# Shortening the life of the "misc" PSUM tiles in routing, block planning and the q/k projection, and moving projection, value and output steps within the attention loop

A Trainium2 kernel in Tile, reviewed for correctness before it was run.

## The reference

~~~python
import numpy as np
import jax
import jax.numpy as jnp
def _softmax(x, axis=-1):
    return jax.nn.softmax(x, axis=axis)
def _gelu(x):
    return jax.nn.gelu(x, approximate=True)
def _silu(x):
    return jax.nn.silu(x)
def _sigmoid(x):
    return jax.nn.sigmoid(x)
def _layernorm(x, axis=-1, eps=1e-05):
    m = jnp.mean(x, axis=axis, keepdims=True)
    v = jnp.var(x, axis=axis, keepdims=True)
    return (x - m) / jnp.sqrt(v + eps)
def _scatter_add(tgt, idx, src, axis=0):
    return tgt.at[idx].add(src)
def _segment_sum(src, seg, n):
    return jax.ops.segment_sum(src, seg, n)
kernel_name = 'mk_prb_d1_jaxref_r8_fd708a'
def setup_inputs(seed: int=0):
    np.random.seed(seed)
    _w = jnp.asarray
    def _L0_attn_setup():
        import jax, jax.numpy as jnp
        import numpy as np
        N_HEADS = 16
        LOCAL_WINDOW = 64
        ROPE_BASE = 10000.0
        def _rotate_half(x):
            x1 = x[..., 0::2]
            x2 = x[..., 1::2]
            return jnp.stack((-x2, x1), axis=-1).reshape(x.shape)
        def _rope_cache(T, hd, dtype):
            half = hd // 2
            inv_freq = 1.0 / ROPE_BASE ** (jnp.arange(half, dtype=dtype) / half)
            t = jnp.arange(T, dtype=dtype)
            freqs = t[:, None] * inv_freq[None, :]
            cos = jnp.repeat(jnp.cos(freqs), 2, axis=-1)
            sin = jnp.repeat(jnp.sin(freqs), 2, axis=-1)
            return (cos, sin)
        key = jax.random.key(seed)
        k1, k2, k3, k4 = jax.random.split(key, 4)
        B, T, C = (2, 256, 128)
        x = jax.random.normal(k1, (B, T, C), dtype=jnp.float32)
        Wqkv = jax.random.normal(k2, (3 * C, C), dtype=jnp.float32) * 0.02
        Wproj = jax.random.normal(k3, (C, C), dtype=jnp.float32) * 0.02
        bproj = jax.random.normal(k4, (C,), dtype=jnp.float32) * 0.02
        return {'x': x, 'Wqkv': Wqkv, 'Wproj': Wproj, 'bproj': bproj}
    _L0_attn_in = _L0_attn_setup()
    def _L0_ffn_setup():
        import jax, jax.numpy as jnp
        import numpy as np
        NUM_EXPERTS = 8
        TOP_K = 2
        D = 128
        H = 4 * D
        B, S = (4, 256)
        key = jax.random.key(seed)
        ks = jax.random.split(key, 8)
        s = 0.02
        return {'x': jax.random.normal(ks[0], (B, S, D), dtype=jnp.float32), 'gate_w': jax.random.normal(ks[1], (NUM_EXPERTS, D), dtype=jnp.float32) * s, 'gate_b': jnp.zeros((NUM_EXPERTS,), dtype=jnp.float32), 'w1': jax.random.normal(ks[2], (NUM_EXPERTS, D, H), dtype=jnp.float32) * s, 'b1': jnp.zeros((NUM_EXPERTS, H), dtype=jnp.float32), 'w2': jax.random.normal(ks[3], (NUM_EXPERTS, H, D), dtype=jnp.float32) * s, 'b2': jnp.zeros((NUM_EXPERTS, D), dtype=jnp.float32)}
    _L0_ffn_in = _L0_ffn_setup()
    _d = {'L0_attn_x': _L0_attn_in['x'], 'L0_attn_Wqkv': _L0_attn_in['Wqkv'], 'L0_attn_Wproj': _L0_attn_in['Wproj'], 'L0_attn_bproj': _L0_attn_in['bproj'], 'L0_ffn_gate_w': _L0_ffn_in['gate_w'], 'L0_ffn_gate_b': _L0_ffn_in['gate_b'], 'L0_ffn_w1': _L0_ffn_in['w1'], 'L0_ffn_b1': _L0_ffn_in['b1'], 'L0_ffn_w2': _L0_ffn_in['w2'], 'L0_ffn_b2': _L0_ffn_in['b2']}
    _x0 = _d['L0_attn_x']
    _d['L0_attn_x'] = jax.random.normal(jax.random.fold_in(jax.random.key(seed), 1), (32, 256, 128), dtype=_x0.dtype)
    del _x0
    return _d
def reference(L0_attn_x, L0_attn_Wqkv, L0_attn_Wproj, L0_attn_bproj, L0_ffn_gate_w, L0_ffn_gate_b, L0_ffn_w1, L0_ffn_b1, L0_ffn_w2, L0_ffn_b2):
    def _L0_attn_ref(x, Wqkv, Wproj, bproj):
        import jax, jax.numpy as jnp
        import numpy as np
        N_HEADS = 16
        LOCAL_WINDOW = 64
        ROPE_BASE = 10000.0
        def _rotate_half(x):
            x1 = x[..., 0::2]
            x2 = x[..., 1::2]
            return jnp.stack((-x2, x1), axis=-1).reshape(x.shape)
        def _rope_cache(T, hd, dtype):
            half = hd // 2
            inv_freq = 1.0 / ROPE_BASE ** (jnp.arange(half, dtype=dtype) / half)
            t = jnp.arange(T, dtype=dtype)
            freqs = t[:, None] * inv_freq[None, :]
            cos = jnp.repeat(jnp.cos(freqs), 2, axis=-1)
            sin = jnp.repeat(jnp.sin(freqs), 2, axis=-1)
            return (cos, sin)
        B, T, C = x.shape
        H = N_HEADS
        hd = C // H
        qkv = (x @ Wqkv.T).reshape(B, T, 3, H, hd).transpose(2, 0, 3, 1, 4)
        q, k, v = (qkv[0], qkv[1], qkv[2])
        cos, sin = _rope_cache(T, hd, x.dtype)
        cos = cos[None, None]
        sin = sin[None, None]
        q = q * cos + _rotate_half(q) * sin
        k = k * cos + _rotate_half(k) * sin
        scale = 1.0 / jnp.sqrt(jnp.asarray(hd, dtype=x.dtype))
        scores = jnp.einsum('bhqd,bhkd->bhqk', q, k) * scale
        i = jnp.arange(T)[:, None]
        j = jnp.arange(T)[None, :]
        allow = (j <= i) & (jnp.abs(i - j) <= LOCAL_WINDOW)
        scores = jnp.where(allow[None, None], scores, jnp.asarray(-jnp.inf, dtype=x.dtype))
        attn = jax.nn.softmax(scores, axis=-1)
        y = jnp.einsum('bhqk,bhkd->bhqd', attn, v)
        y = y.transpose(0, 2, 1, 3).reshape(B, T, C)
        return y @ Wproj.T + bproj
    def _L0_ffn_ref(x, gate_w, gate_b, w1, b1, w2, b2):
        import jax, jax.numpy as jnp
        import numpy as np
        NUM_EXPERTS = 8
        TOP_K = 2
        D = 128
        H = 4 * D
        B, S = (4, 256)
        orig_shape = x.shape
        xf = x.reshape(-1, orig_shape[-1])
        gates = xf @ gate_w.T + gate_b
        weights, indices = jax.lax.top_k(gates, TOP_K)
        weights = jax.nn.softmax(weights, axis=-1)
        out = jnp.zeros_like(xf)
        for e in range(NUM_EXPERTS):
            w_e = jnp.sum(weights * (indices == e), axis=-1, keepdims=True)
            h = jax.nn.gelu(xf @ w1[e] + b1[e], approximate=False)
            out = out + w_e * (h @ w2[e] + b2[e])
        return out.reshape(orig_shape)
    x = L0_attn_x
    xn = _layernorm(x, axis=-1)
    x = x + _L0_attn_ref(xn, L0_attn_Wqkv, L0_attn_Wproj, L0_attn_bproj) + _L0_ffn_ref(xn, L0_ffn_gate_w, L0_ffn_gate_b, L0_ffn_w1, L0_ffn_b1, L0_ffn_w2, L0_ffn_b2)
    return x
_drawn_inputs = setup_inputs
def setup_inputs(seed=0):
    import zlib
    import numpy as np
    out = dict(_drawn_inputs(seed))
    spreads = {'L0_ffn_gate_b': (0.0, 0.1), 'L0_ffn_b1': (0.0, 0.48), 'L0_ffn_b2': (0.0, 0.1)}
    factors = {'L0_attn_Wqkv': 6.39, 'L0_attn_Wproj': 6.27, 'L0_attn_bproj': 2.773}
    for name, (base, spread) in spreads.items():
        noise = np.random.default_rng([zlib.crc32(name.encode()), seed]).standard_normal(out[name].shape)
        drawn = base * np.exp(spread * noise) if base else spread * noise
        out[name] = jnp.asarray(drawn.astype(out[name].dtype))
    for name, factor in factors.items():
        out[name] = (out[name] * factor).astype(out[name].dtype)
    return out
~~~

## The kernel before

This version deadlocked:

~~~text
DeadlockException: Deadlock detected!
Tile pb_3697 (needed by I-3703, InstMatmult from kernel.py::349) is waiting for a slot of tag 'misc' of pool 'ps_m' (bufs=2); all of that tag's slots are held by pf_3645, pk8_3685.
If the tiles on a line above must be live at the same time, raise bufs= for their tag or give some of them another tag.
  line 938, in kernel: with _tile.TileContext(nc) as tc:
~~~

~~~python
import math
from contextlib import ExitStack
import numpy as np
import concourse.bass as bass
import concourse.tile as tile
from concourse import mybir
from concourse.masks import make_identity
from concourse._compat import with_exitstack
F32 = mybir.dt.float32
I32 = mybir.dt.int32
BF16 = mybir.dt.bfloat16
AF = mybir.ActivationFunctionType
ALU = mybir.AluOpType
AX = mybir.AxisListType
PSUM = bass.MemoryType.PSUM
P = 128
NH = 16
HD = 8
WIN = 64
T = 256
NE = 8
EPS = 1e-5
ROPE_BASE = 10000.0
NEG = -1.0e30
TB = 512
NT = TB // P
BT = 256
NB = 71
ER = 8192 + BT
NG = 4
HB = 64
NR = HB + 12
C_MQ = 0
C_MK = 256
C_PICK = 448
C_COS = 704
C_SIN = 960
C_PRE = 1216
C_TIE = 1344
C_NUM = 1352
C_BASE = 1360
C_RUN = C_BASE + NE
C_BLK = C_RUN + 17 * NE
C_ROW = C_BLK + NB
C_VOID = C_ROW + 128
C_ALL = C_VOID + 30
ROW = 129
def constants():
    f = np.float32
    c = np.zeros((P, C_ALL), f)
    p = np.arange(P)
    e = np.arange(NE)
    c[:, C_PRE : C_PRE + P] = p[:, None] < p[None, :]
    c[:, C_TIE : C_TIE + NE] = NE - e
    c[:, C_NUM : C_NUM + NE] = e
    c[:, C_BLK : C_BLK + NB] = np.arange(NB)
    c[:, C_ROW : C_ROW + 128] = p[:, None] + P * np.arange(128)[None, :]
    c[:, C_BASE : C_BASE + NE] = ER * e
    c[:, C_RUN : C_RUN + 17 * NE] = np.arange(17 * NE) % 17 > 0
    v = np.arange(30)[None, :]
    c[:, C_VOID : C_VOID + 30] = 2 * 8192 + BT * (v // 2) + 2 * p[:, None] + v % 2
    r = (p % HB)[:, None]
    k = np.arange(2 * HB)[None, :]
    ok = (k >= r) & (k <= r + WIN)
    c[:, C_MQ : C_MQ + 2 * HB] = np.where(ok & (k >= HB), f(0), f(NEG))
    c[:, C_MQ + 2 * HB : C_MQ + 4 * HB] = np.where(ok, f(0), f(NEG))
    q = np.arange(HB)[None, :]
    c[:, C_MK : C_MK + HB] = np.where(q >= r, f(0), f(NEG))
    c[:, C_MK + HB : C_MK + 2 * HB] = np.where(q <= r, f(0), f(NEG))
    c[:, C_MK + 2 * HB : C_MK + 3 * HB] = NEG
    for i in range(4):
        at = C_PICK + HB * i
        c[:HB, at : at + HB] = np.eye(HB, dtype=f)
        c[HB + 3 * i : HB + 3 * i + 3, at : at + HB] = 1
    half = HD // 2
    inv = f(1.0) / f(ROPE_BASE) ** (np.arange(half, dtype=f) / f(half))
    freq = np.arange(T, dtype=f)[None, :] * inv[p % 32 // 8][:, None]
    c[:, C_COS : C_COS + T] = np.cos(freq)
    c[:, C_SIN : C_SIN + T] = np.sin(freq) * np.where(p % 8 < 4, f(-1), f(1))[:, None]
    return c, np.zeros((P, 2 * P), f)
@with_exitstack
def tile_layer(
    ctx: ExitStack,
    tc: tile.TileContext,
    x: bass.AP,
    wqkv: bass.AP,
    wproj: bass.AP,
    bproj: bass.AP,
    gate_w: bass.AP,
    gate_b: bass.AP,
    w1: bass.AP,
    b1: bass.AP,
    w2: bass.AP,
    b2: bass.AP,
    cst: bass.AP,
    zero: bass.AP,
    out: bass.AP,
):
    nc = tc.nc
    B, _, D = x.shape
    H = w1.shape[2]
    NHC = H // P
    NU = B * T // TB
    NN = NU * NT
    GN = NN // NG
    NI = NB - 2 * B * T // BT
    xf = x.rearrange("b t d -> (b t) d")
    of = out.rearrange("b t d -> (b t) d")
    keep = ctx.enter_context(tc.tile_pool(name="keep", bufs=1))
    def kept(name, shape, dtype=F32):
        return keep.tile(shape, dtype, tag=name, name=name)
    EN = mybir.EngineType
    ctx.enter_context(
        tc.manual_schedule(engines={EN.PE, EN.DVE, EN.Activation, EN.SP, EN.Pool})
    )
    pools = ExitStack()
    def pool(name, bufs, **kw):
        return pools.enter_context(tc.tile_pool(name=name, bufs=bufs, **kw))
    fixed, work = pool("fixed", 1), pool("work", 2)
    ps_m, ps_s = pool("ps_m", 2, space=PSUM), pool("ps_s", 1, space=PSUM)
    ps_y = pool("ps_y", 2, space=PSUM)
    early = ExitStack()
    xnp = early.enter_context(tc.tile_pool(name="xnp", bufs=1))
    small = early.enter_context(tc.tile_pool(name="small", bufs=2))
    xns = [xnp.tile([P, NT, ROW], F32, tag=f"xn{u}", name=f"xn{u}") for u in range(NU)]
    raw = ExitStack()
    rawp = raw.enter_context(tc.tile_pool(name="raw", bufs=1))
    ident = kept("ident", [P, P])
    make_identity(nc, ident)
    c = kept("c", [P, C_ALL])
    wqkv_n = rawp.tile([P, 3, D], F32, tag="wqkv_n", name="wqkv_n")
    gw_n = rawp.tile([NE, D], F32, tag="gw_n", name="gw_n")
    wproj_n = rawp.tile([P, D], F32, tag="wproj_n", name="wproj_n")
    gb = kept("gb", [P, NE])
    b1_n = kept("b1_n", [NE, H])
    b2_n = rawp.tile([NE, D], F32, tag="b2_n", name="b2_n")
    bp_n = rawp.tile([NE, D], F32, tag="bp_n", name="bp_n")
    nc.scalar.dma_start(out=gw_n, in_=gate_w)
    nc.scalar.dma_start(out=gb, in_=gate_b.partition_broadcast(P))
    nc.scalar.dma_start(out=bp_n, in_=bproj.partition_broadcast(NE))
    nc.scalar.dma_start(out=b2_n, in_=b2)
    xs = []
    for u in range(NU):
        xu = kept(f"x{u}", [P, NT, D])
        nc.sync.dma_start(
            out=xu, in_=xf[u * TB : (u + 1) * TB, :].rearrange("(n p) d -> p n d", p=P)
        )
        if u == 0:
            nc.sync.dma_start(out=wqkv_n, in_=wqkv.rearrange("(t p) c -> p t c", p=P))
            nc.sync.dma_start(out=c, in_=cst)
        if u == 1:
            nc.sync.dma_start(out=wproj_n, in_=wproj)
            nc.sync.dma_start(out=b1_n, in_=b1)
        xs.append(xu)
    xs_d = tc.dram_tile([NE * ER + NI * BT, ROW], F32, name="xs_d")
    ys_d = tc.dram_tile([2 * B * T + (NE + NI) * BT, D], F32, name="ys_d")
    b2_d = tc.dram_tile([NE, D], F32, name="b2_d")
    cos = c[:, C_COS : C_COS + T].unsqueeze(1).to_broadcast([P, 2, T])
    sin = c[:, C_SIN : C_SIN + T].unsqueeze(1).to_broadcast([P, 2, T])
    wT = kept("wT", [P, 3, D])
    gwT = kept("gwT", [P, NE])
    wpT = kept("wpT", [P, D])
    nhalf = kept("nhalf", [P, NT])
    w_all = kept("w_all", [P, NN, NE])
    wts = kept("wts", [P, NN, 2])
    top = kept("top", [P, 2, NN])
    slot = kept("slot", [P, NN, 2], I32)
    run = kept("run", [P, NE, GN + 1])
    ends = kept("ends", [1, NE], I32)
    exps = kept("exps", [1, 2, NB], I32)
    b1_b = kept("b1_b", [P, NHC, NB])
    ones = kept("ones", [P, P])
    xnT = [kept(f"xnT{u}", [P, TB]) for u in range(NU)]
    def weights(misc):
        pw = misc("pw")
        for t in range(3):
            nc.tensor.transpose(pw[:, t * D : (t + 1) * D], wqkv_n[:, t, :], ident)
        nc.vector.tensor_copy(wT[:, 2, :], pw[:, 2 * D : 3 * D])
        for t in range(2):
            natural = pw[:, t * D : (t + 1) * D].rearrange(
                "p (i s d) -> p i d s", i=4, s=4
            )
            nc.vector.tensor_copy(
                wT[:, t, :].rearrange("p (i d s) -> p i d s", i=4, d=HD), natural
            )
        pw2 = misc("pw2")
        nc.tensor.matmul(pw2[:, 0:NE], lhsT=gw_n, rhs=ident[0:NE, 0:NE], start=True, stop=True)
        nc.vector.tensor_copy(gwT, pw2[:, 0:NE])
    def weights_late(misc):
        pw3 = misc("pw3")
        nc.tensor.transpose(pw3[:, 0:D], wproj_n, ident)
        nc.vector.tensor_copy(wpT, pw3[:, 0:D])
        nc.vector.tensor_add(b2_n, b2_n, bp_n)
        nc.sync.dma_start(out=b2_d[:, :], in_=b2_n)
    mq = kept("mq", [P, 2, 2 * HB], BF16)
    unit = kept("unit", [P, P], BF16)
    unit2 = kept("unit2", [P, HB], BF16)
    pick_i = kept("pick_i", [NR, 4, HB], BF16)
    own, nxt, non = (slice(C_MK + HB * n, C_MK + HB * (n + 1)) for n in range(3))
    def masks():
        nc.vector.tensor_copy(
            mq, c[:, C_MQ : C_MQ + 4 * HB].rearrange("p (n k) -> p n k", n=2)
        )
        nc.vector.tensor_copy(unit2[0:HB, :], ident[0:HB, 0:HB])
        nc.vector.tensor_copy(unit2[HB:P, :], ident[HB:P, HB:P])
        nc.vector.tensor_copy(unit, ident)
        nc.vector.tensor_copy(
            pick_i, c[0:NR, C_PICK : C_PICK + 4 * HB].rearrange("p (i k) -> p i k", i=4)
        )
    def norm(u, small, misc):
        st = small.tile([P, NT, 6], F32, tag="st", name=f"st{u}")
        mv = small.tile([P, NT, 2], F32, tag="mv", name=f"mv{u}")
        for n in range(NT):
            nc.vector.bn_stats(st[:, n, :], xs[u][:, n, :])
            nc.vector.bn_aggr(mv[:, n, :], st[:, n, :])
            if n == 1:
                yield
        ve = small.tile([P, NT], F32, tag="ve", name=f"ve{u}")
        nc.vector.tensor_scalar_add(ve, mv[:, :, 1], EPS)
        rstd = small.tile([P, NT], F32, tag="rstd", name=f"rstd{u}")
        att.then(lambda: nc.gpsimd.tensor_tensor(rstd, ve, nhalf, ALU.pow))
        yield
        off = small.tile([P, NT], F32, tag="off", name=f"off{u}")
        nc.vector.scalar_tensor_tensor(off, mv[:, :, 0], -1.0, rstd, ALU.mult, ALU.mult)
        xn = xns[u]
        for n in range(NT):
            nc.scalar.activation(
                xn[:, n, 0:D], xs[u][:, n, :], AF.Identity,
                bias=off[:, n : n + 1], scale=rstd[:, n : n + 1],
            )
        yield
        pt = misc(f"pt{u}")
        for n in range(NT):
            nc.tensor.transpose(pt[:, n * P : (n + 1) * P], xn[:, n, 0:D], ident)
        nc.scalar.copy(xnT[u], pt)
        yield
        pg = misc(f"pg{u}")
        for n in range(NT):
            nc.tensor.matmul(
                pg[:, n * NE : (n + 1) * NE], lhsT=xnT[u][:, n * P : (n + 1) * P],
                rhs=gwT, start=True, stop=True,
            )
        nc.vector.tensor_add(
            w_all[:, u * NT : (u + 1) * NT, :],
            pg[:, 0 : NT * NE].rearrange("p (n e) -> p n e", e=NE),
            gb.unsqueeze(1).to_broadcast([P, NT, NE]),
        )
    def route(g, rt, misc):
        tiles = slice(g * GN, (g + 1) * GN)
        def temp(name, shape, dtype=F32):
            return rt.tile(shape, dtype, tag=name, name=f"{name}_{g}")
        def wide(a):
            return a.unsqueeze(2).to_broadcast([P, GN, NE])
        def highest(w, k):
            m = top[:, k, tiles]
            nc.vector.tensor_reduce(m, w, AX.X, ALU.max)
            oh = temp(f"oh{k}", [P, GN, NE])
            nc.vector.tensor_tensor(oh, w, wide(m), ALU.is_equal)
            nc.vector.tensor_mul(
                oh, oh, c[:, C_TIE : C_TIE + NE].unsqueeze(1).to_broadcast([P, GN, NE])
            )
            yield
            t = temp("t", [P, GN])
            nc.vector.tensor_reduce(t, oh, AX.X, ALU.max)
            nc.vector.tensor_tensor(oh, oh, wide(t), ALU.is_equal)
            return oh
        w = w_all[:, tiles, :]
        oh0 = yield from highest(w, 0)
        rest = temp("rest", [P, GN, NE])
        nc.vector.scalar_tensor_tensor(rest, oh0, NEG, w, ALU.mult, ALU.add)
        yield
        oh1 = yield from highest(rest, 1)
        both = temp("both", [P, GN, NE])
        nc.vector.tensor_add(both, oh0, oh1)
        flat = both.rearrange("p n e -> p (n e)")
        n = GN * NE
        pre = misc(f"pre{g}")
        nc.tensor.matmul(
            pre[:, 0:n], lhsT=c[:, C_PRE : C_PRE + P], rhs=flat, start=True, stop=True
        )
        nc.tensor.matmul(pre[:, n : 2 * n], lhsT=ones, rhs=flat, start=True, stop=True)
        tot = temp("tot", [P, NE, GN + 1])
        nc.scalar.copy(
            tot[:, :, 1:], pre[:, n : 2 * n].rearrange("p (n e) -> p e n", e=NE)
        )
        nc.scalar.copy(
            tot[:, :, 0], run[:, :, GN] if g else c[:, C_BASE : C_BASE + NE]
        )
        yield
        nc.vector.tensor_tensor_scan(
            run.rearrange("p e n -> p (e n)"), c[:, C_RUN : C_RUN + NE * (GN + 1)],
            tot.rearrange("p e n -> p (e n)"), 0.0, ALU.mult, ALU.add,
        )
        row = temp("row", [P, GN, NE])
        nc.vector.tensor_add(
            row, pre[:, 0:n].rearrange("p (n e) -> p n e", e=NE),
            run[:, :, 0:GN].rearrange("p e n -> p n e"),
        )
        for k, oh in enumerate((oh0, oh1)):
            if k:
                yield
            nc.vector.tensor_mul(oh, oh, row)
            with nc.allow_low_precision(reason="whole numbers"):
                nc.vector.tensor_reduce(slot[:, tiles, k], oh, AX.X, ALU.add)
    def blocks(rt, misc):
        def temp(name, shape, dtype=F32):
            return rt.tile(shape, dtype, tag=name, name=name)
        after, base = run[:, :, GN], c[:, C_BASE : C_BASE + NE]
        nc.vector.tensor_copy(ends, after[0:1, :])
        nb_i = temp("nb_i", [P, NE], I32)
        nc.vector.scalar_tensor_tensor(nb_i, after, float(BT - 1), base, ALU.add, ALU.subtract)
        nc.vector.tensor_single_scalar(
            nb_i, nb_i, BT.bit_length() - 1, ALU.arith_shift_right
        )
        nb = temp("nb", [P, NE])
        nc.vector.tensor_copy(nb, nb_i)
        f = temp("f", [P, 3, NE])
        nc.vector.tensor_tensor_scan(f[:, 1, :], ones[:, 0:NE], nb, 0.0, ALU.mult, ALU.add)
        nc.vector.tensor_sub(f[:, 0, :], f[:, 1, :], nb)
        yield
        idle = NE * ER - (NB - NI) * BT
        nc.vector.scalar_tensor_tensor(
            f[:, 2, :], f[:, 0, :], -float(BT), base, ALU.mult, ALU.add
        )
        nc.vector.tensor_scalar_add(f[:, 2, :], f[:, 2, :], -float(idle))
        pf = misc("pf")
        for k in range(3):
            nc.tensor.matmul(
                pf[0:NE, k : k + 1], lhsT=f[:, k, :], rhs=ident[:, 0:1], start=True, stop=True
            )
        fT = temp("fT", [NE, 4])
        nc.vector.tensor_copy(fT[:, 0:3], pf[0:NE, 0:3])
        blk = c[0:NE, C_BLK : C_BLK + NB]
        oh = temp("ohb", [NE, NB])
        nc.vector.tensor_scalar(oh, blk, fT[:, 0:1], None, ALU.is_ge)
        nc.vector.scalar_tensor_tensor(oh, blk, fT[:, 1:2], oh, ALU.is_lt, ALU.mult)
        yield
        pb = misc("pb")
        num = temp("num", [NE, 1])
        nc.tensor.matmul(
            pf[0:NE, 4:5], lhsT=c[:, C_NUM : C_NUM + NE], rhs=ident[:, 0:1], start=True, stop=True
        )
        nc.vector.tensor_copy(num, pf[0:NE, 4:5])
        for k, a in enumerate((num, fT[:, 2:3])):
            nc.tensor.matmul(
                pf[0:1, 8 + k * NB : 8 + (k + 1) * NB], lhsT=a, rhs=oh, start=True, stop=True
            )
        for k in range(NHC):
            nc.tensor.matmul(
                pb[:, k * NB : (k + 1) * NB], lhsT=b1_n[:, k * P : (k + 1) * P], rhs=oh,
                start=True, stop=True,
            )
        nc.scalar.copy(b1_b.rearrange("p k b -> p (k b)"), pb[:, 0 : NHC * NB])
        yield
        nc.vector.tensor_copy(exps[:, 0, :], pf[0:1, 8 : 8 + NB])
        at = temp("at", [1, NB])
        nc.vector.tensor_scalar(
            at, c[0:1, C_BLK : C_BLK + NB], float(BT), float(idle), ALU.mult, ALU.add
        )
        nc.vector.tensor_add(exps[:, 1, :], at, pf[0:1, 8 + NB : 8 + 2 * NB])
        ex, den = temp("ex", [P, NN]), temp("den", [P, NN])
        nc.vector.tensor_sub(ex, top[:, 1, :], top[:, 0, :])
        nc.scalar.activation(ex, ex, AF.Exp)
        yield
        nc.vector.tensor_scalar_add(den, ex, 1.0)
        nc.vector.reciprocal(wts[:, :, 0], den)
        nc.vector.tensor_mul(wts[:, :, 1], wts[:, :, 0], ex)
    spread, returned = [], []
    gap = kept("gap", [1, 1])
    def numbers(u, k):
        at = C_ROW + 64 * k + NT * u
        nc.gpsimd.tensor_copy(xns[u][:, :, D].bitcast(I32), c[:, at : at + NT])
    def spread_tile(n, k):
        spread.append(
            nc.gpsimd.indirect_dma_start(
                out=xs_d,
                out_offset=bass.IndirectOffsetOnAxis(ap=slot[:, n, k : k + 1], axis=0),
                in_=xns[n // NT][:, n % NT, :],
                in_offset=None,
            )
        )
    def apart(transfers, name):
        transfers = [t.ins for t in transfers]
        for t in transfers:
            tc.add_to_no_dep_group(name, t)
        for t in transfers:
            tc.declare_no_dep(t, group=name, reason="rows of their own")
    class Attention:
        def __init__(self, us, pools):
            self.us = us
            self.work, self.ps_m, self.ps_y, self.ps_s, fixed = pools
            self.fixed = fixed
            self.vsts, self.kms, self.qms, self.rss = [], [], [], []
            self.qk, self.half = {}, {}
            self.seqs = {}
            self.ended = set()
            self.later = []
            self.past = []
        def then(self, work):
            self.later.append(work)
        def flush(self):
            for work in self.later:
                work()
            self.later.clear()
        def clear(self, n):
            fixed = self.fixed
            vst = fixed.tile([P, 3, 4, 2, 32], F32, tag=f"vst{n}", name=f"vst{n}")
            nc.gpsimd.memset(vst, 1.0)
            self.vsts.append(vst)
            km = fixed.tile([P, 4, HB + T], F32, tag=f"km{n}", name=f"km{n}")
            nc.gpsimd.memset(km, 0.0)
            self.kms.append(km)
            qm = fixed.tile([P, 4, T], F32, tag=f"qm{n}", name=f"qm{n}")
            nc.gpsimd.memset(qm, 0.0)
            self.qms.append(qm)
        def masks(self, n):
            fixed = self.fixed
            pair = []
            for o, kinds in enumerate(((own, nxt, own, nxt), (non, own, nxt, own))):
                rs = fixed.tile([NR, 4, T], BF16, tag=f"rs{n}{o}", name=f"rs{n}{o}")
                for j, kind in enumerate(kinds):
                    nc.scalar.copy(
                        rs[0:HB, :, j * HB : (j + 1) * HB],
                        c[0:HB, kind].unsqueeze(1).to_broadcast([HB, 4, HB]),
                    )
                pair.append(rs)
            self.rss.append(pair)
        def misc(self, name, dtype=F32):
            return self.ps_m.tile(
                [P, 2048 // mybir.dt.size(dtype)], dtype, tag="misc", name=name
            )
        def project(self, u, t):
            name = "qk"[t]
            a = self.misc(f"p{name}{u}")
            nc.tensor.matmul(a, lhsT=wT[:, t, :], rhs=xnT[u], start=True, stop=True)
            rb = self.work.tile([P, 2, T], F32, tag="rot", name=f"rot{name}{u}")
            nc.vector.stream_shuffle(
                rb.rearrange("p b t -> p (b t)"), a, [n ^ 4 for n in range(32)]
            )
            self.then(lambda: nc.gpsimd.tensor_mul(rb, rb, sin))
            self.half[u, t] = a, rb
        def turn(self, u, t):
            name = "qk"[t]
            a, rb = self.half[u, t]
            ra = self.work.tile(
                [P, 2, T], F32, tag=f"{name}T", name=f"{name}T{u}", bufs=2 + t
            )
            nc.vector.tensor_mul(ra, a.rearrange("p (b t) -> p b t", t=T), cos)
            self.half[u, t] = ra, rb
        def sum(self, u, t):
            ra, rb = self.half.pop((u, t))
            nc.vector.tensor_add(ra, ra, rb)
            self.qk[u, t] = ra
        def alone(self, z, t):
            a = self.qk[z // 2, t][:, z % 2, :]
            to = (self.qms, self.kms)[t][z % 3]
            at = HB * t
            for s in range(4):
                nc.sync.dma_start(out=to[s::4, s, at : at + T], in_=a[s::4, :])
        def v(self, z):
            u, t0 = z // 2, z % 2 * T
            pv = self.misc(f"pv{z}")
            for n in range(2):
                nc.tensor.matmul(
                    pv[:, n * P : (n + 1) * P],
                    lhsT=xnT[u][:, t0 + n * P : t0 + (n + 1) * P],
                    rhs=wT[:, 2, :], start=True, stop=True,
                )
            for rows, tiles, frm in (
                (slice(0, P), slice(0, 2), slice(0, 2)),
                (slice(0, HB), slice(2, 3), slice(1, 2)),
                (slice(HB, P), slice(2, 3), slice(0, 1)),
            ):
                flat = self.vsts[z % 3][rows, tiles].rearrange("p n i o k -> p (n i o k)")
                step = flat.ap[-1][0]
                n = tiles.stop - tiles.start
                nc.scalar.copy(
                    bass.AP(
                        tensor=flat.tensor, offset=flat.offset,
                        ap=[flat.ap[0], [64 * step, 4 * n], [48 * step, 2], [step, 16]],
                    ),
                    pv[rows, frm.start * P : frm.stop * P].rearrange(
                        "p (i o k) -> p i o k", o=2, k=16
                    ),
                )
        def high(self, z, m, ip):
            q, km = self.qk[z // 2, 0][:, z % 2, :], self.kms[z % 3]
            ps = self.ps_s.tile([P, 2, 4, P], F32, tag="sh", name=f"sh{z}_{m}{ip}")
            def masks():
                for ii in range(2):
                    half = slice(HB * ii, HB * ii + HB)
                    for h in range(2):
                        which = 0 if m == 0 and h == 0 else 1
                        nc.tensor.matmul(
                            ps[HB * h : HB * h + HB, ii, :, :],
                            lhsT=unit2[half, :],
                            rhs=mq[half, which, :].unsqueeze(1).to_broadcast([HB, 4, 2 * HB]),
                            start=True, stop=False, skip_group_check=True,
                        )
            def scores():
                for h in range(2):
                    t = 2 * m + h
                    for ii in range(2):
                        r = slice(32 * (2 * ip + ii), 32 * (2 * ip + ii) + 32)
                        nc.tensor.matmul(
                            ps[HB * h : HB * h + HB, ii, :, :],
                            lhsT=q[r, t * HB : (t + 1) * HB],
                            rhs=km[r, :, t * HB : (t + 2) * HB],
                            start=False, stop=True, skip_group_check=True,
                        )
                        yield
            def drain():
                if (m, ip) == (0, 0):
                    self.seqs[z] = dict(
                        mx=self.work.tile([P, 2, 4, 4], F32, tag="mx", name=f"mx{z}")
                    )
                mx = self.seqs[z]["mx"][:, m, 2 * ip : 2 * ip + 2, :]
                nc.vector.tensor_reduce(mx, ps, AX.X, ALU.max, negate=True)
                self.past.append(mx[0:1, 0, 0:1])
            return masks, scores, drain
        def parts(self, z):
            mx = self.seqs[z]["mx"]
            pc = self.work.tile([P, 2, 4, 4, 3], BF16, tag="pc", name=f"pc{z}")
            at = [pc[:, :, :, :, n].rearrange("p m s i -> p m i s") for n in range(3)]
            rest = self.work.tile([P, 2, 4, 4], F32, tag="rest", name=f"rest{z}")
            nc.vector.tensor_copy(at[0], mx)
            nc.vector.tensor_sub(rest, mx, at[0])
            nc.vector.tensor_copy(at[1], rest)
            nc.vector.tensor_sub(at[2], rest, at[1])
            self.seqs[z]["pc"] = pc
            self.past.append(pc[0:1, 0, 0, 0, 2:3])
        def parts_rows(self, z):
            pc = self.seqs[z]["pc"]
            pm = self.misc(f"pm{z}", BF16)
            for s in range(4):
                for m in range(2):
                    nc.tensor.transpose(
                        pm[HB:NR, s * T + m * P : s * T + m * P + P],
                        pc[:, m, s, :, :].rearrange("p i n -> p (i n)"), unit,
                    )
            for rs in self.rss[z % 2]:
                nc.scalar.copy(
                    rs[HB:NR, :, :], pm[HB:NR, :].rearrange("p (s t) -> p s t", s=4)
                )
        def less(self, z, n, ip):
            k, qm, rs = self.qk[z // 2, 1][:, z % 2, :], self.qms[z % 3], self.rss[z % 2]
            ps = self.ps_s.tile([P, 2, 4, P], F32, tag="sl", name=f"sl{z}_{n}{ip}")
            def masks():
                for ii in range(2):
                    for e in range(2):
                        nc.tensor.matmul(
                            ps[HB * e : HB * e + HB, ii, :, :],
                            lhsT=pick_i[:, 2 * ip + ii, :],
                            rhs=rs[e][:, :, n * P : (n + 1) * P],
                            start=True, stop=False, skip_group_check=True,
                        )
            def scores():
                does = ((0, 0, 0, P), (1, 1, HB, P)) if n == 0 else (
                    (0, 2, 0, P), (1, 1, 0, HB), (1, 3, HB, P))
                for e, kt, lo, hi in does:
                    for ii in range(2):
                        r = slice(32 * (2 * ip + ii), 32 * (2 * ip + ii) + 32)
                        nc.tensor.matmul(
                            ps[HB * e : HB * e + HB, ii, :, lo:hi],
                            lhsT=k[r, kt * HB : (kt + 1) * HB],
                            rhs=qm[r, :, n * P + lo : n * P + hi],
                            start=False, stop=True, skip_group_check=True,
                        )
                        yield
            def drain():
                pr = self.work.tile([P, 2, 4, P], F32, tag="pr", name=f"pr{z}_{n}{ip}", bufs=3)
                nc.scalar.activation(pr, ps, AF.Exp, scale=1.0 / math.sqrt(HD))
                self.seqs[z]["pr", n, ip] = pr
            return masks, scores, drain
        def values(self, z, n):
            q = self.seqs[z]
            py = self.ps_y.tile([P, 4, P], F32, tag="y", name=f"y{z}_{n}")
            for tile_, lo, hi in ((0, 0, P),) if n == 0 else ((2, 0, HB), (1, HB, P)):
                for o in range(2):
                    for i in range(4):
                        nc.tensor.matmul(
                            py[32 * i : 32 * i + 32, 2 * o : 2 * o + 2, lo:hi],
                            lhsT=self.vsts[z % 3][:, tile_, i, o, :],
                            rhs=q["pr", n, i // 2][:, i % 2, 2 * o : 2 * o + 2, lo:hi],
                            start=True, stop=True, skip_group_check=True,
                        )
            if n == 0:
                q["yt"] = self.work.tile([P, 4, 8, 32], F32, tag="yt", name=f"yt{z}", bufs=1)
            nc.vector.transpose(
                q["yt"][:, :, 4 * n : 4 * n + 4, :].rearrange("p s n k -> p s (n k)"), py
            )
            if n == 0:
                self.past.append(q["yt"][0:1, 0, 0, 0:1])
        def divide(self, z):
            flat = self.seqs[z]["yt"].rearrange("p s n k -> p (s n k)")
            step = flat.ap[-1][0]
            def view(at, ap):
                return bass.AP(
                    tensor=flat.tensor, offset=flat.offset + at * step,
                    ap=[flat.ap[0]] + [[x * step, y] for x, y in ap],
                )
            rc = self.work.tile([P, 4, 8], F32, tag="rc", name=f"rc{z}")
            nc.vector.reciprocal(rc, view(30, [(248, 4), (32, 8)]))
            yn = self.work.tile([P, 8, 4, HD], F32, tag="yn", name=f"yn{z}", bufs=1)
            nc.vector.tensor_mul(
                yn.rearrange("p n s d -> p s n d"),
                view(0, [(264, 4), (32, 8), (1, HD)]),
                rc.unsqueeze(3).to_broadcast([P, 4, 8, HD]),
            )
            yT = self.work.tile([P, T], F32, tag="yT", name=f"yT{z}")
            nc.vector.transpose(yT, yn.rearrange("p n s d -> p (n s d)"))
            self.seqs[z]["yT"] = yT
            self.past.append(yT[0:1, 0:1])
        def end(self, z):
            u, b, yT = z // 2, z % 2, self.seqs.pop(z)["yT"]
            po = self.misc(f"pj{z}")
            for n in range(2):
                nc.tensor.matmul(
                    po[:, n * D : (n + 1) * D], lhsT=yT[:, n * P : (n + 1) * P], rhs=wpT,
                    start=True, stop=True,
                )
            self.ended.add(z)
            xb = xs[u][:, 2 * b : 2 * b + 2, :]
            nc.vector.tensor_add(xb, po[:, 0 : 2 * D].rearrange("p (n d) -> p n d", d=D), xb)
            self.past.append(xb[0:1, 0, 0:1])
        def run(self, beside):
            us = self.us
            first, stop = 2 * us[0], 2 * us[-1] + 2
            for z in range(first, stop + 4):
                def live(y):
                    return first <= y < stop
                for r in range(4):
                    hi = self.high(z, r // 2, r % 2) if live(z) else None
                    lz, ln = (z - 2, 1) if r < 2 else (z - 1, 0)
                    lo = self.less(lz, ln, 1 - r % 2) if live(lz) else None
                    both = [w for w in (hi, lo) if w is not None]
                    for w in reversed(both):
                        w[0]()
                    going = [w[1]() for w in both]
                    while going:
                        going = [g for g in going if next(g, going) is not going]
                    for w in both:
                        w[2]()
                    u = z // 2 + 1
                    more = live(z) and u in us
                    if r == 0:
                        if z % 2 and more:
                            self.sum(u, 0)
                            self.turn(u, 1)
                        if live(z - 2):
                            self.values(z - 2, 0)
                        if live(z - 1):
                            self.parts_rows(z - 1)
                    if r == 1:
                        if live(z):
                            self.v(z)
                        if z % 2:
                            if more:
                                self.sum(u, 1)
                            if live(z - 3):
                                self.end(z - 3)
                        elif more and z:
                            self.project(u, 0)
                            self.turn(u, 0)
                        if live(z) and live(z + 1):
                            self.alone(z + 1, 1)
                    if r == 2:
                        if z == 0:
                            self.project(u, 0)
                            self.turn(u, 0)
                        if live(z - 2):
                            self.values(z - 2, 1)
                            self.divide(z - 2)
                        if live(z):
                            self.alone(z, 0)
                    if r == 3:
                        if live(z):
                            self.parts(z)
                        if z % 2 == 0:
                            if live(z - 3):
                                self.end(z - 3)
                            if more:
                                self.project(u, 1)
                    next(beside, None)
                    self.flush()
                    self.past.clear()
            for _ in beside:
                pass
    att = Attention(list(range(NU)), (work, ps_m, ps_y, ps_s, fixed))
    misc = att.misc
    nc.gpsimd.memset(nhalf, -0.5)
    for n in range(3):
        att.clear(n)
    nc.gpsimd.memset(ones, 1.0)
    for n, _ in enumerate(norm(0, small, misc)):
        att.flush()
        if n == 1:
            weights(misc)
        if n == 2:
            masks()
        if n == 3:
            for t in (1, 0):
                att.project(0, t)
                att.flush()
                if t == 0:
                    att.sum(0, 1)
                    att.alone(0, 1)
                att.turn(0, t)
            att.sum(0, 0)
    weights_late(misc)
    raw.close()
    def experts():
        with (
            tc.tile_pool(name="wt", bufs=5) as wt,
            tc.tile_pool(name="hid", bufs=2) as hid,
            tc.tile_pool(name="io", bufs=2) as io,
        ):
            def load(b):
                e = nc.sync.value_load(exps[0:1, 0, b : b + 1], min_val=0, max_val=NE - 1)
                r = nc.sync.value_load(
                    exps[0:1, 1, b : b + 1], min_val=0, max_val=NE * ER + (NI - 1) * BT
                )
                x = wt.tile([P, 2, ROW], F32, tag="xg", name=f"xg{b}")
                nc.sync.dma_start(
                    out=x, in_=xs_d[bass.ds(r, BT), :].rearrange("(p n) d -> p n d", n=2)
                )
                a = wt.tile([P, H], F32, tag="w1", name=f"w1_{b}")
                nc.sync.dma_start(out=a, in_=w1[bass.ds(e, 1), :, :].rearrange("o d h -> (o d) h"))
                z = wt.tile([P, NHC, D], F32, tag="w2", name=f"w2_{b}")
                nc.sync.dma_start(
                    out=z, in_=w2[bass.ds(e, 1), :, :].rearrange("o (k p) d -> p (o k) d", p=P)
                )
                bias = wt.tile([P, D], F32, tag="b2", name=f"b2_{b}")
                nc.sync.dma_start(out=bias, in_=b2_d[bass.ds(e, 1), :].to_broadcast([P, D]))
                return x, a, z, bias
            def turn(b, x):
                pt = misc(f"pxg{b}")[:, 0:BT]
                for n in range(2):
                    nc.tensor.transpose(pt[:, n * P : (n + 1) * P], x[:, n, 0:D], ident)
                xT = io.tile([P, BT], F32, tag="xT", name=f"xgT{b}")
                nc.vector.tensor_copy(xT, pt)
                at = io.tile([P, 2], I32, tag="at", name=f"at{b}", bufs=4)
                nc.vector.tensor_copy(at, x[:, :, D].bitcast(I32))
                return xT, at
            def up(b, xT, a):
                h = hid.tile([P, NHC, BT], F32, tag="h", name=f"h{b}")
                for k, tag in ((0, "sh"), (2, "sl")):
                    ph = ps_s.tile([P, 2, 4, P], F32, tag=tag, name=f"ph{b}_{k}").rearrange(
                        "p o s t -> p (o s t)"
                    )
                    for j in range(2):
                        nc.tensor.matmul(
                            ph[:, j * BT : (j + 1) * BT],
                            lhsT=a[:, (k + j) * P : (k + j + 1) * P], rhs=xT,
                            start=True, stop=True,
                        )
                    for j in range(2):
                        nc.scalar.activation(
                            h[:, k + j, :], ph[:, j * BT : (j + 1) * BT], AF.Gelu,
                            bias=b1_b[:, k + j, b : b + 1],
                        )
                return h
            def down(b, h, z, bias, at):
                po = ps_y.tile([P, 4, P], F32, tag="y", name=f"po{b}").rearrange(
                    "p s t -> p (s t)"
                )[:, 0 : 2 * D].rearrange("p (n d) -> p n d", n=2)
                for n in range(2):
                    for k in range(NHC):
                        nc.tensor.matmul(
                            po[:, n, :], lhsT=h[:, k, n * P : (n + 1) * P], rhs=z[:, k, :],
                            start=(k == 0), stop=(k == NHC - 1),
                        )
                y = io.tile([P, 2, D], F32, tag="y", name=f"yg{b}", bufs=4)
                nc.vector.tensor_add(y, po, bias.unsqueeze(1).to_broadcast([P, 2, D]))
                for n in range(2):
                    returned.append(
                        nc.gpsimd.indirect_dma_start(
                            out=ys_d,
                            out_offset=bass.IndirectOffsetOnAxis(ap=at[:, n : n + 1], axis=0),
                            in_=y[:, n, :],
                            in_offset=None,
                        )
                    )
                    nc.gpsimd.memset(gap, 0.0)
            ahead = [load(b) for b in range(4)]
            yield
            yield
            (xT, at), last = turn(0, ahead[0][0]), None
            for b in range(NB):
                x, a, z, bias = ahead.pop(0)
                now, to = xT, at
                if b + 1 < NB:
                    xT, at = turn(b + 1, ahead[0][0])
                h = up(b, now, a)
                if last is not None:
                    down(*last)
                if b + 4 < NB:
                    ahead.append(load(b + 4))
                last = (b, h, z, bias, to)
            down(*last)
    late = ExitStack()
    def collect(fin):
        def rows(u):
            y = fin.tile([P, 2, NT, D], F32, tag="yc", name=f"yc{u}", bufs=3)
            for k in range(2):
                at = k * B * T + u * TB
                nc.sync.dma_start(
                    out=y[:, k], in_=ys_d[at : at + TB, :].rearrange("(n p) d -> p n d", p=P)
                )
            return y
        ahead = [rows(0), rows(1)]
        yield
        for u in range(NU):
            if u + 2 < NU:
                ahead.append(rows(u + 2))
            while 2 * u + 1 not in att.ended:
                yield
            y = ahead.pop(0)
            r = fin.tile([P, NT, D], F32, tag="r", name=f"r{u}", bufs=2)
            for j in range(0, NT, 2):
                for i in (j, j + 1):
                    for k in range(2):
                        nc.scalar.mul(y[:, k, i, :], y[:, k, i, :], wts[:, u * NT + i, k : k + 1])
                two = slice(j, j + 2)
                nc.gpsimd.tensor_add(r[:, two, :], y[:, 0, two, :], xs[u][:, two, :])
                nc.gpsimd.tensor_add(r[:, two, :], y[:, 1, two, :], r[:, two, :])
                yield
            nc.sync.dma_start(
                out=of[u * TB : (u + 1) * TB, :].rearrange("(n p) d -> p n d", p=P), in_=r
            )
    def beside():
        rt = early.enter_context(tc.tile_pool(name="rt", bufs=1))
        void = rt.tile([P, NE, 2, ROW], F32, tag="void", name="void")
        nc.gpsimd.memset(void, 0.0)
        def fill(first, n):
            at = C_VOID + 2 * first
            nc.gpsimd.tensor_copy(
                void[:, 0:n, :, D].bitcast(I32),
                c[:, at : at + 2 * n].rearrange("p (n k) -> p n k", k=2),
            )
        due = {u: u - 1 if u < 4 else 6 + 15 * (u - 4) // 4 for u in range(1, NU)}
        done, slots = [0], []
        def norms():
            going = []
            for now in range(NN * 4):
                if now in (2, 5):
                    att.masks(now // 5)
                for u in [u for u, at in due.items() if at == now]:
                    numbers(u, 0)
                    going.append((u, norm(u, small, misc)))
                    if u < 4:
                        next(going[-1][1])
                still = []
                for u, g in going:
                    if next(g, g) is g:
                        done.append(u)
                    else:
                        still.append((u, g))
                going = still
                yield
                if len(done) == NU:
                    return
        def routes():
            for g in range(NG):
                while not all(u in done for u in range(NU // NG * g, NU // NG * (g + 1))):
                    yield
                yield from route(g, rt, misc)
                slots.append(g)
                yield
            yield from blocks(rt, misc)
        def scatters():
            for g in range(NG):
                while g not in slots:
                    yield
                for n in range(2 * GN):
                    k, tile_ = n // GN, g * GN + n % GN
                    if k and n % NT == 0:
                        numbers(tile_ // NT, 1)
                    nc.gpsimd.tensor_copy(gap, att.past[0] if n % 2 == 0 else att.past[-1])
                    spread_tile(tile_, k)
                    if n % 2:
                        yield
        numbers(0, 0)
        rows = NE * ER
        fill(NE, NI)
        spread.append(
            nc.sync.dma_start(
                out=xs_d[rows : rows + NI * BT, :].rearrange("(j p n) d -> p j n d", p=P, n=2),
                in_=void[:, 0:NI],
            )
        )
        lanes = [scatters(), norms(), routes()]
        while lanes:
            lanes = [lane for lane in lanes if next(lane, lane) is not lane]
            yield
        fill(0, NE)
        for e in range(NE):
            end = nc.sync.value_load(
                ends[0:1, e : e + 1], min_val=ER * e, max_val=ER * (e + 1) - BT
            )
            spread.append(
                nc.sync.dma_start(
                    out=xs_d[bass.ds(end, BT), :].rearrange("(p n) d -> p n d", n=2),
                    in_=void[:, e],
                )
            )
        apart(spread, "spread")
        early.close()
        yield from experts()
        apart(returned, "returned")
        yield from collect(late.enter_context(tc.tile_pool(name="fin", bufs=1)))
    att.run(beside())
    late.close()
    pools.close()
_INS = [
    "L0_attn_x", "L0_attn_Wqkv", "L0_attn_Wproj", "L0_attn_bproj", "L0_ffn_gate_w",
    "L0_ffn_gate_b", "L0_ffn_w1", "L0_ffn_b1", "L0_ffn_w2", "L0_ffn_b2",
]
_OUTS = [((32, 256, 128), "float32")]
def kernel(**inputs):
    import concourse.bacc as _bacc
    import concourse.tile as _tile
    from concourse.bass_utils import run_bass_kernel_spmd as _run
    nc = _bacc.Bacc("TRN2", target_bir_lowering=False, num_devices=1)
    arrays, args = {}, []
    given = {name: np.ascontiguousarray(inputs[name]) for name in _INS}
    given["const_cols"], given["const_experts"] = constants()
    for name, a in given.items():
        arrays[f"in_{name}_dram"] = a
        args.append(
            nc.dram_tensor(
                f"in_{name}_dram", a.shape, mybir.dt.from_np(a.dtype), kind="ExternalInput"
            ).ap()
        )
    for i, (shape, dtype) in enumerate(_OUTS):
        dt = mybir.dt.from_np(np.dtype(dtype))
        args.append(nc.dram_tensor(f"out_{i}_dram", shape, dt, kind="ExternalOutput").ap())
    with _tile.TileContext(nc) as tc:
        tile_layer(tc, *args)
    r = _run(nc, [arrays], core_ids=[0])
    return r.results[0]["out_0_dram"]
~~~

## The change

The earlier version ran out of the two "misc" PSUM slots because `pf` and the projection tile stayed live across yields; `pre` also stayed live across one. The new version drains each such tile in the step that fills it: ScalarE copies `pre` into `row` and `pn` into `nums`, the expert number becomes column 3 of `fT`, and `turn` is folded into `project`. For even z, `v` and `end` also move to other rounds. The arithmetic is meant to stay the same.

~~~diff
--- before.py
+++ after.py
@@ -278,8 +278,10 @@
         nc.tensor.matmul(
             pre[:, 0:n], lhsT=c[:, C_PRE : C_PRE + P], rhs=flat, start=True, stop=True
         )
         nc.tensor.matmul(pre[:, n : 2 * n], lhsT=ones, rhs=flat, start=True, stop=True)
+        row = temp("row", [P, GN, NE])
+        nc.scalar.copy(row, pre[:, 0:n].rearrange("p (n e) -> p n e", e=NE))
         tot = temp("tot", [P, NE, GN + 1])
         nc.scalar.copy(
             tot[:, :, 1:], pre[:, n : 2 * n].rearrange("p (n e) -> p e n", e=NE)
         )
@@ -290,13 +292,9 @@
         nc.vector.tensor_tensor_scan(
             run.rearrange("p e n -> p (e n)"), c[:, C_RUN : C_RUN + NE * (GN + 1)],
             tot.rearrange("p e n -> p (e n)"), 0.0, ALU.mult, ALU.add,
         )
-        row = temp("row", [P, GN, NE])
-        nc.vector.tensor_add(
-            row, pre[:, 0:n].rearrange("p (n e) -> p n e", e=NE),
-            run[:, :, 0:GN].rearrange("p e n -> p n e"),
-        )
+        nc.vector.tensor_add(row, row, run[:, :, 0:GN].rearrange("p e n -> p n e"))
         for k, oh in enumerate((oh0, oh1)):
             if k:
                 yield
             nc.vector.tensor_mul(oh, oh, row)
@@ -327,38 +325,40 @@
         for k in range(3):
             nc.tensor.matmul(
                 pf[0:NE, k : k + 1], lhsT=f[:, k, :], rhs=ident[:, 0:1], start=True, stop=True
             )
+        nc.tensor.matmul(
+            pf[0:NE, 3:4], lhsT=c[:, C_NUM : C_NUM + NE], rhs=ident[:, 0:1], start=True, stop=True
+        )
         fT = temp("fT", [NE, 4])
-        nc.vector.tensor_copy(fT[:, 0:3], pf[0:NE, 0:3])
+        nc.vector.tensor_copy(fT, pf[0:NE, 0:4])
         blk = c[0:NE, C_BLK : C_BLK + NB]
         oh = temp("ohb", [NE, NB])
         nc.vector.tensor_scalar(oh, blk, fT[:, 0:1], None, ALU.is_ge)
         nc.vector.scalar_tensor_tensor(oh, blk, fT[:, 1:2], oh, ALU.is_lt, ALU.mult)
         yield
+        pn = misc("pn")
+        for k in range(2):
+            nc.tensor.matmul(
+                pn[0:1, k * NB : (k + 1) * NB], lhsT=fT[:, 3 - k : 4 - k], rhs=oh,
+                start=True, stop=True,
+            )
+        nums = temp("nums", [1, 2, NB])
+        nc.scalar.copy(nums.rearrange("p k b -> p (k b)"), pn[0:1, 0 : 2 * NB])
         pb = misc("pb")
-        num = temp("num", [NE, 1])
-        nc.tensor.matmul(
-            pf[0:NE, 4:5], lhsT=c[:, C_NUM : C_NUM + NE], rhs=ident[:, 0:1], start=True, stop=True
-        )
-        nc.vector.tensor_copy(num, pf[0:NE, 4:5])
-        for k, a in enumerate((num, fT[:, 2:3])):
-            nc.tensor.matmul(
-                pf[0:1, 8 + k * NB : 8 + (k + 1) * NB], lhsT=a, rhs=oh, start=True, stop=True
-            )
         for k in range(NHC):
             nc.tensor.matmul(
                 pb[:, k * NB : (k + 1) * NB], lhsT=b1_n[:, k * P : (k + 1) * P], rhs=oh,
                 start=True, stop=True,
             )
         nc.scalar.copy(b1_b.rearrange("p k b -> p (k b)"), pb[:, 0 : NHC * NB])
         yield
-        nc.vector.tensor_copy(exps[:, 0, :], pf[0:1, 8 : 8 + NB])
+        nc.vector.tensor_copy(exps[:, 0, :], nums[:, 0, :])
         at = temp("at", [1, NB])
         nc.vector.tensor_scalar(
             at, c[0:1, C_BLK : C_BLK + NB], float(BT), float(idle), ALU.mult, ALU.add
         )
-        nc.vector.tensor_add(exps[:, 1, :], at, pf[0:1, 8 + NB : 8 + 2 * NB])
+        nc.vector.tensor_add(exps[:, 1, :], at, nums[:, 1, :])
         ex, den = temp("ex", [P, NN]), temp("den", [P, NN])
         nc.vector.tensor_sub(ex, top[:, 1, :], top[:, 0, :])
         nc.scalar.activation(ex, ex, AF.Exp)
         yield
@@ -437,12 +437,8 @@
             nc.vector.stream_shuffle(
                 rb.rearrange("p b t -> p (b t)"), a, [n ^ 4 for n in range(32)]
             )
             self.then(lambda: nc.gpsimd.tensor_mul(rb, rb, sin))
-            self.half[u, t] = a, rb
-        def turn(self, u, t):
-            name = "qk"[t]
-            a, rb = self.half[u, t]
             ra = self.work.tile(
                 [P, 2, T], F32, tag=f"{name}T", name=f"{name}T{u}", bufs=2 + t
             )
             nc.vector.tensor_mul(ra, a.rearrange("p (b t) -> p b t", t=T), cos)
@@ -645,30 +641,27 @@
                     more = live(z) and u in us
                     if r == 0:
                         if z % 2 and more:
                             self.sum(u, 0)
-                            self.turn(u, 1)
                         if live(z - 2):
                             self.values(z - 2, 0)
                         if live(z - 1):
                             self.parts_rows(z - 1)
                     if r == 1:
-                        if live(z):
-                            self.v(z)
                         if z % 2:
+                            if live(z):
+                                self.v(z)
                             if more:
                                 self.sum(u, 1)
-                            if live(z - 3):
-                                self.end(z - 3)
                         elif more and z:
                             self.project(u, 0)
-                            self.turn(u, 0)
+                        if live(z - 3):
+                            self.end(z - 3)
                         if live(z) and live(z + 1):
                             self.alone(z + 1, 1)
                     if r == 2:
                         if z == 0:
                             self.project(u, 0)
-                            self.turn(u, 0)
                         if live(z - 2):
                             self.values(z - 2, 1)
                             self.divide(z - 2)
                         if live(z):
@@ -676,12 +669,12 @@
                     if r == 3:
                         if live(z):
                             self.parts(z)
                         if z % 2 == 0:
-                            if live(z - 3):
-                                self.end(z - 3)
                             if more:
                                 self.project(u, 1)
+                            if live(z):
+                                self.v(z)
                     next(beside, None)
                     self.flush()
                     self.past.clear()
             for _ in beside:
@@ -704,9 +697,8 @@
                 att.flush()
                 if t == 0:
                     att.sum(0, 1)
                     att.alone(0, 1)
-                att.turn(0, t)
             att.sum(0, 0)
     weights_late(misc)
     raw.close()
     def experts():
~~~

## The check

The check is the build for the chip, then a run in the instruction-level simulator with its race detector on. The run must end, and the outputs must be finite and agree with the reference within bounds. The ways it can end:

A. it passes
B. a data race: two accesses to the same memory (SBUF, PSUM or DRAM) that nothing orders, a PSUM bank conflict among them
C. a semaphore race: a wait that different increments can meet, or an increment or clear that is not ordered with a wait and can change what the wait sees
D. deadlock or hang: instructions wait on each other for ever, whether the build finds the cycle, the simulator stops, or the run times out
E. NaN or inf turns up in an output or on the way
F. wrong values: finite, but they differ from the reference by more than the check allows
G. a read of memory that was never written or still holds another tile's data, or an access out of bounds
H. the build refuses the kernel: no space, an operand or instruction that the hardware rules do not allow, or a check of the builder such as low-precision accumulation
I. the chip stops the program with an error

## The review, before the run

**"misc" slots (2).** All five engines are under `manual_schedule`, so a deadlock needs a tile whose readers come after a later allocation in program order.
- `project` fills `a`, and `stream_shuffle` and `tensor_mul(ra, a…)` read it at once.
- `pre` is read by the `row` and `tot` copies before the yield, and `pf` by `tensor_copy(fT, pf[0:NE, 0:4])`.
- `pn`, `pb`, `pv`, `pm`, `pj`, `pt`, `pg` and `pxg` are each drained where they are filled.

At most one is live at any allocation, so the reported cycle is gone.

**Other slots.**
- `kT` has 3. `project(u,1)` at z=2u-2, r=3 now allocates k[u] while k[u-1] and k[u-2] are live. k[u-3] was last read at z=2u-3, r=1, so it fits.
- `qT` has 2: q[u-1] ends at z=2u-1, and q[u+1] starts at z=2u, r=1.
- `rot`, `pr` (3), `yt`, `yT`, `sh`, `sl`, `y`, and the expert pools (5 weight buffers, 4 loads ahead) also fit.
- PSUM is 2+4+2 = 8 banks.

**SBUF.** `nums` adds about 0.5 KiB to `rt`. keep, fixed, work, xnp, small and rt sum to about 212,000 bytes. The SBUF page of the Trainium skill puts usable space at about 208 KiB, or 212,992 bytes. It is tight but fits.

**Values.** `fT[:, 3 - k : 4 - k]` gives the expert number for k=0 and the offset for k=1, matching `nums[:, 0]` and `nums[:, 1]`. All four columns of `pf` are written before the copy. Several `start=True` matmuls share a bank, but each is complete on its own. The PSUM page of the Trainium skill says such a start clears bits, not data. `row` gets the same sum as before.

**Moved steps.** `v(z)` still comes after `values(z-3,1)` and before `values(z,0)`. `end(z-3)` at r=1 follows `divide(z-3)` at r=2 of z-1.

**Projection against norm, the least trusted place.** `project(u,t)` reads `xnT[u]`, which only `norm(u)` writes, in the segment ending at its fourth yield. For u=1, `due[1]` is 0:
- Call 0 of `beside` (z=0, r=0) advances `norm(1)` twice: the extra `next` for `u < 4`, then the ordinary one. It stops at yield 2, with `rstd` queued.
- Call 1 (r=1) takes it to yield 3, with `xn` written.
- Call 2 (r=2) would issue the transposes and `nc.scalar.copy(xnT[u], pt)`.

At z=0, r=2, `if z == 0: self.project(u, 0)` stands before `next(beside, None)`, so it runs before call 2. The matmul with `rhs=xnT[1]` therefore precedes the transposes that feed `xnT[1]` on the in-order PE queue. No earlier write exists for it to wait on. Tile can only make the later ScalarE copy wait for this read, so there is no race, but the matmul takes never-written bytes. `xnT1` is a `keep` tile with its own tag, so no older data lies there, only the simulator's NaN fill.

The step numbering agrees with the old report. `norm(15)` starts at call 47, which puts `pf` in call 58 and `pb` in call 59. `pk8` is issued by the main loop at z=14, r=3, between the two, exactly as the message lists them.

The other projections are safe. `project(1,1)` at r=3 follows call 2. `project(2,0)` at z=2, r=1 follows call 3, which finishes `xnT[2]`. The old code has the same early read, but it failed at scheduling and never reached the simulator.

If the read itself is not reported, NaN passes through `pq1` and `qT1` into the scores of sequences 2 and 3 and then into the output.

Chances: A 8%, B 3%, C 1%, D 7%, E 33%, F 4%, G 40%, H 3%, I 1%.

Forecast: G

## The result

The version read memory that it had not written, or went out of bounds.

~~~text
RuntimeError: Attempt to read data for sbuf tensor xnT1_172 (id: 61) accessed memory that's uninitialized
~~~

## The repair

A later version passed the same check. Against the failing version:

~~~diff
--- before.py
+++ after.py
@@ -701,6 +701,10 @@
             att.sum(0, 0)
     weights_late(misc)
     raw.close()
+    second = norm(1, small, misc)
+    for _ in range(2):
+        next(second)
+    att.flush()
     def experts():
         with (
             tc.tile_pool(name="wt", bufs=5) as wt,
@@ -839,8 +843,8 @@
                     att.masks(now // 5)
                 for u in [u for u, at in due.items() if at == now]:
                     numbers(u, 0)
-                    going.append((u, norm(u, small, misc)))
-                    if u < 4:
+                    going.append((u, second if u == 1 else norm(u, small, misc)))
+                    if 1 < u < 4:
                         next(going[-1][1])
                 still = []
                 for u, g in going:
~~~

## Which parts matter

Each of these was run through the same check:

- only the part of the repair at lines 704 to 704 (from `def experts():`) of the failing version: read memory that it had not written, or went out of bounds, as before

## Why

**The fault.** `xnT[1]` is read before anything writes it. The only writer is `nc.scalar.copy(xnT[u], pt)` in `norm`, in the segment that ends at that generator's fourth yield. The first reader in code order is `project(1, 0)`, whose matmul has `rhs=xnT[u]`. It is issued by `if z == 0:` / `self.project(u, 0)` at z=0, r=2, where `u = z // 2 + 1` is 1.

**The order, counted in calls of `beside`.** Each round r issues its own work first and reaches `next(beside, None)` only at its end.
- Call 0 (z=0, r=0): `due[1]` is 0, so `norm(1)` is created. `if u < 4:` / `next(going[-1][1])` takes it to yield 1 and the ordinary step to yield 2. The `ALU.pow` for `rstd` is queued, and `self.flush()` issues it after the call.
- Call 1 (r=1): `off` and `xn` are written, up to yield 3.
- Round 2: `project(1, 0)` is issued first. Call 2 then issues the transposes and the copy into `xnT[1]`.

The read is therefore one call too early. With no earlier write of `xnT[1]`, dependency tracking has nothing on that tile for the matmul to wait on. The transposes that feed `pt` also stand behind it on the same engine. `xnT1` is a `kept` tile under its own tag, so its bytes had never been written. The tool names exactly that tensor: "sbuf tensor xnT1_172 ... accessed memory that's uninitialized". It does not name the reading instruction; code order singles out `project(1, 0)`.

The version before has the same call at the same place. It stopped at the deadlock while being built, so this read was never simulated there. The change shortened the `misc` lifetimes and let the run reach it.

**The repair.** The first hunk, above `def experts():`, creates `second = norm(1, small, misc)`, advances it to yield 2 and flushes. The second hunk hands that generator to the lane with `second if u == 1 else norm(u, small, misc)` and drops the extra step for u=1 with `1 < u < 4`. Call 0 then reaches yield 3 and call 1 reaches yield 4. The copy into `xnT[1]` now precedes `project(1, 0)` in code, and the matmul has a write to wait for. This cures the fault: the data exists when it is read.

**What the parts decide.** The first hunk alone failed as before. That matches the count: `second` stops at yield 2 without touching `xnT[1]`, while the lane still makes a fresh `norm(1)` on the old timetable. The handover in the second hunk is needed. The second hunk alone would use an undefined name (not run).

`att.flush()` in the first hunk is also needed by the code. Call 0 computes `off` from `rstd`, and the queued `pow` would otherwise be issued only after that call (not run).

`1 < u < 4` does not seem essential. With `u < 4` kept, call 0 would carry `second` to yield 4, still before round 2 (not run). It keeps the work spread over two calls.

**Not settled.** The printed outcome of the partial run gives no tensor name, so it is matched to the first failure only by kind.

## On a chip

It would do harm on a chip: nothing makes the matmul of `project(1, 0)` wait for `xnT[1]`, so it would multiply whatever bytes lie in that SBUF tile. The q values of sequences 2 and 3 would be wrong, and through them the softmax and the output. This rests on the code; no chip run is shown.

## The review in hindsight

The review forecast G and named the tensor the tool reported. The deciding step was to count the yields of `norm(1)` against the calls of `beside`, and to see that `project(1, 0)` "stands before `next(beside, None)`, so it runs before call 2". It also saw that no earlier write exists to wait on, so this is not a race, and that the old version held the same read behind its deadlock.

Checking the step numbering against `pf`, `pk8` and `pb` in the earlier deadlock report gave the count independent support.

One small gap: "The other projections are safe" is argued only for `project(1,1)` and `project(2,0)`. Later ones need a line of their own. `project(u,0)` comes at round 8u-7, while `norm(u)` writes `xnT[u]` in call `due[u]` + 2 for u = 2 and 3, and in call `due[u]` + 3 from u = 4. For u=3 that is call 4 against round 17, and for u=15 it is call 50 against round 113. The conclusion holds.

## What to carry to other kernels

Where generators are stepped from inside a main loop, number the calls and compare, for the first trips, the call that issues each write with the round that issues its first read. Note whether the round's own work stands before or after the step. Dependency tracking cannot make a read wait for a write that the code issues later, so a read placed ahead of its producer does not wait for it. When a change cures a deadlock found at build time, look also at the unchanged code, because the earlier version never ran it.
